# A change to a kernel

A Trainium2 kernel in raw Bass. Each change is traced through the code before it is run; then its result is given, and at the end why.

## The inputs

From the reference program:

~~~python
kernel_name = 'mk_decoder_preln_d1_seqx_r8_3b52e6'
~~~

The reference program's inputs, by name, type and shape:

~~~text
x: float32 [16, 64, 256]
ctx_512: float32 [16, 64, 64]
L0_attn_wq_codes: float32 [256, 2048]
L0_attn_wq_scales: float32 [8, 2048]
L0_attn_bq: float32 [2048]
L0_attn_wk_codes: float32 [256, 2048]
L0_attn_wk_scales: float32 [8, 2048]
L0_attn_bk: float32 [2048]
L0_attn_wv_codes: float32 [256, 2048]
L0_attn_wv_scales: float32 [8, 2048]
L0_attn_bv: float32 [2048]
L0_attn_wo_codes: float32 [2048, 256]
L0_attn_wo_scales: float32 [64, 256]
L0_attn_bo: float32 [256]
L0_xattn_Wq: float32 [2048, 256]
L0_xattn_w_kc_q: float32 [16, 128, 192]
L0_xattn_w_kc_kv: float32 [16, 128, 64]
L0_xattn_W_qr: float32 [16, 192, 64]
L0_xattn_W_kr: float32 [16, 64, 64]
L0_xattn_Wo: float32 [256, 2048]
L0_ffn_Wg: float32 [16, 256]
L0_ffn_W1: float32 [16, 176, 256]
L0_ffn_W3: float32 [16, 176, 256]
L0_ffn_W2: float32 [16, 256, 176]
L0_ffn_Ws1: float32 [352, 256]
L0_ffn_Ws3: float32 [352, 256]
L0_ffn_Ws2: float32 [256, 352]
~~~

## The kernel

This version passes the check below. Parts that the changes do not touch are left out, as marked.

~~~python
from contextlib import ExitStack
import concourse.bass as bass
from concourse import mybir
F = mybir.dt.float32
R = mybir.dt.float32r
ALU = mybir.AluOpType
ACT = mybir.ActivationFunctionType
AX = mybir.AxisListType.X
NT = 8
NH = 16
NU = 18
INV_SQRT_D = 128.0 ** -0.5
NE = 16
NB = 47
NF = NE
# ... lines 16 to 27 left out
BY_TANH = 8
DIRECT = 4
RINGED = (6, 2)
BLOCKS_OF = [min(NF + 4 * t + 3, NB - DIRECT) for t in range(NT)]
# ... lines 32 to 38 stand in the diff
        if s + 2 < NB:
# ... lines 40 to 70 stand in the diff
        ("values", 0, 2), ("outs", 0, 0), ("parts", 0, 2), ("weights_qk", 2, None), ("v", 1, 2),
        ("values", 0, 3), ("norm", 0, (4, 5)), ("v_out", 1, 2), ("parts", 0, 3), ("v", 1, 3), ("v_out", 1, 3),
        ("scales", 2, 1), ("scales", 2, 2), ("outs", 0, 1), ("scores", 1), ("weights_v", 2),
        ("center", 0, (4, 5)), ("context_turn",), ("outs", 0, 2), ("probs", 1), ("qk", 2, 0), ("exp", 1),
        ("qk", 2, 1), ("qk", 2, 2), ("qk", 2, 3), ("turn", 1, 0), ("v", 2, 0), ("turn", 1, 1), ("values", 1, 0),
# ... lines 76 to 116 left out
def middle():
    yield from [
# ... lines 119 to 185 left out
        ("low", 13, 1), ("block_back", 10), ("block_hidden", 12), ("block_turn", 14), ("low", 14, 0),
        ("low", 14, 1), ("block_back", 11), ("block_down", 9), ("low", 15, 0), ("expert", 15), ("fetch", 19),
        ("block_back", 12), ("block_turn", 15), ("block_hidden", 13), ("block_down", 10), ("low", 15, 1),
        ("block_hidden", 14), ("block_down", 11), ("fetch", 20), ("block_down", 12), ("block_back", 13),
        ("block_turn", 16), ("fetch", 21), ("block_hidden", 15), ("block_down", 13), ("block_turn", 17),
# ... lines 191 to 205 stand in the diff
        yield from step
    yield ("finish",)
ORDER = list(stage_order())
# ... lines 209 to 221 left out
    def wait_ge(self, sem, n):
        if n > self.seen.get(sem.name, 0):
            self.eng.wait_ge(sem, n)
            self.seen[sem.name] = n
class Banks:
    def __init__(self, ap, sem):
        self.ap = [ap[:, 512 * b:512 * b + 512] for b in range(8)]
        self.full = [sem(f"bank{b}_full") for b in range(8)]
        self.drained = [sem(f"bank{b}_drained") for b in range(8)]
        self.turn, self.fills, self.slot = [0] * 8, [0] * 8, {}
        self.lent, self.second = {}, {}
    def place(self, b, *name, steps=1):
        self.turn[b] += 1
        self.fills[b] += steps
        self.slot[name] = b, self.turn[b], self.fills[b]
        return self.ap[b], self.turn[b] - 1
# ... lines 238 to 242 left out
    def two(self, *name):
        return self.slot[name][0], self.second[name]
    def of(self, *name):
        return self.ap[self.slot[name][0]]
# ... lines 247 to 249 left out
    def filled(self, *name):
        b, _, n = self.slot[name]
        return self.full[b], n
    def emptied(self, *name):
        b, n, _ = self.slot[name]
        return self.drained[b], n
    def drain(self, *name):
        return self.drained[self.slot[name][0]]
def b3(t2, c):
    return t2.rearrange("p (a c) -> p a c", c=c)
# ... lines 260 to 264 left out
def program(nc, x, codes, scl, woc, wos, bq, bk, bv, bo, tabs, cks, plan, empty, kvc, wqr, wkr, kckv, wot,
            wqx, kcq, wg, w13, w2, ex, out):
    with ExitStack() as ctx:
        def sem(name):
            return ctx.enter_context(nc.semaphore(name))
        def at(name, offset, shape, dt=F):
            return nc.alloc_sbuf_tensor_at(name, shape, dt, offset=offset)
        ofs = [(nc.sbuf_base + 31) // 32 * 32]
# ... lines 273 to 280 left out
        xs = keep("xs", [128, NT, 256])
        yv_at = ofs[0]
        xTh = keep("xTh", [128, 2, 1024], R)
        xTl = keep("xTl", [128, 2, 1024], R)
# ... lines 285 to 292 stand in the diff
        bks = keep("bks", [128, NH])
        bvs = keep("bvs", [128, NH])
        cksb = keep("cksb", [128, 2, 64])
        rowb = keep("rowb", [128, 256])
        bv2 = keep("bv2", [128, NH, 2], R)
        bst = keep("bst", [128, 4, 8])
        half = keep("half", [128, 1])
        eps = keep("eps", [128, 1])
        rst = keep("rst", [128, 4])
# ... lines 302 to 311 left out
        xh = keep("xh", [128, 4, 256])
        cst = keep("cst", [128, 221])
        bias_rows = [cksb[0:2, :, :].rearrange("p a s -> p (a s)"), cst[0:2, 0:128]]
        MF = ofs[0]
        raw = [at(f"raw{i}", MF + 12288 * i, [128, 3, 2, 512]) for i in range(2)]
# ... lines 317 to 319 left out
        W = at("W", R1, [128, 2, 3, 2048], R)
        Ah = at("Ah", R1, [128, 2, 2, 1536], R)
        Al = at("Al", R1 + 24576, [128, 2, 2, 1536], R)
        R2 = R1 + 49152
        R3 = R2 + 36864
# ... lines 325 to 342 left out
        def corner(k):
            def take(name, shape, dt=F):
                size = 4
                for d in shape[1:]:
                    size *= d
                size = (size + 31) // 32 * 32
                assert spare[2 * k] + size <= spare[2 * k + 1]
                spare[2 * k] += size
                return at(name, spare[2 * k] - size, shape, dt)
# ... lines 352 to 355 left out
        one, spent = corner(3)("one", [128, 1]), corner(3)("spent", [128, 4])
# ... lines 357 to 363 left out
        yv = [at(f"yv{i}", yv_at + 4096 * i, [128, 4, 256]) for i in range(4)]
        wo = at("wo", R2, [128, NH, 256], R)
        S2 = R2 + 16384
        sclB = at("sclB", S2, [128, 3, 2, 512])
        wor = at("wor", S2 + 12288, [128, 4, 256])
        wob = at("wob", S2 + 16384, [128, 4, 256])
# ... lines 370 to 391 left out
        PT = [at(f"PT{i}", R3 + 32768 + 2048 * i, [128, 512]) for i in range(2)]
        OTh = [at(f"OTh{i}", R3 + 36864 + 2048 * i, [128, 512], R) for i in range(2)]
        OTl = [at(f"OTl{i}", R3 + 40960 + 2048 * i, [128, 512], R) for i in range(2)]
        qP = [at("qP0", R3, [128, 8, 512]), at("qP1", R2 + 16896, [128, 8, 512])]
        tt = [at(f"tt{i}", R3 + 16384 + 2048 * i, [128, 512]) for i in range(4)]
# ... lines 397 to 405 stand in the diff
            size = 4 * shape[1]
            ring[0] += n * size
            assert ring[0] <= sm_end
# ... lines 409 to 422 left out
        rows_of = nc.dram_tensor("rows_of_experts", (SPARE + 128, ROW), F).ap()
        parts_of = nc.dram_tensor("parts_of_tokens", (4 * 1024, 256), F).ap()
        tri128 = cst[:, 0:128]
        late, thr, list_at, weight_at = cst[:, 128:128 + NL], cst[:, 160:168], cst[:, 168:169], cst[:, 169:170]
        dst_id = cst[:, 173:205].bitcast(i32)
        count16 = cst[:, 205:221]
# ... lines 429 to 440 stand in the diff
        d_ex = [sem(f"expert{i}_in") for i in range(NE)]
        d_scat = [sem(f"tile{t}_out") for t in range(NT)]
# ... lines 443 to 451 stand in the diff
        s_mx, s_exp, s_sum, s_rs = sem("row_max"), sem("exp"), sem("row_sum"), sem("row_inverse")
        s_pb, s_match = sem("probs"), sem("matches")
        s_ot_hi, s_outs, s_x2, s_xb = sem("ot_hi"), sem("outs"), sem("x2"), sem("x_bias")
        s_kvt, s_kv2 = sem("kv_turned"), sem("kv2")
# ... lines 456 to 464 left out
        s_bsl, s_bx_hi, s_bt_hi, s_one = (sem(n) for n in ("bsilu", "bx_hi", "bt_hi", "one"))
        s_sum4 = sem("sum4")
        s_sl, s_sl2, s_gt_hi, s_y = sem("silu"), sem("silu2"), sem("gt_hi"), sem("y")
# ... lines 468 to 478 stand in the diff
            return [b3(t[:, 512 * n:512 * n + 512], 64) for n in range(2)]
        def by_side(t):
# ... lines 481 to 490 left out
        def tensor_program():
# ... lines 492 to 500 left out
            def take(*name, steps=1):
                b = ring.pop(0)
                ring.append(b)
                free(b)
                return b, ps.place(b, *name, steps=steps)[0]
            def warm(n):
# ... lines 507 to 516 stand in the diff
                g, hq = divmod(c, 4)
                for i in range(4):
                    te.wait_ge(*ps.emptied("xT", 0, 4 * g + i))
                te.wait_ge(*wqk(hq, h))
                for m in range(2):
                    b, ap = take("qk", c, h, m)
                    n = 0
                    for kt in range(2):
                        for xp in (xTh, xTl):
                            mm = pe.matmul(ap, W[:, kt, m, 512 * hq + 128 * h:512 * hq + 128 * h + 128],
                                           xp[:, kt, 512 * g:512 * g + 512], start=(n == 0), stop=(n == 3))
                            n += 1
                    mm.then_inc(ps.full[b], 1)
            def v(c, i):
# ... lines 531 to 536 stand in the diff
                    for xp in (xTh, xTl):
                        mm = pe.matmul(ap, xp[:, kt, 128 * t:128 * t + 128], W[:, kt, 2, 512 * hq:512 * hq + 512],
                                       start=(n == 0), stop=(n == 3))
                        n += 1
                mm.then_inc(ps.full[b], 1)
            def scores(c):
                for h in range(4):
                    for m in range(2):
                        te.wait_ge(*ps.emptied("qk", c, h, m))
# ... lines 546 to 567 left out
            def values(c, i):
# ... lines 569 to 574 left out
                else:
                    two = ring[0:2]
# ... lines 577 to 611 left out
            def bias():
# ... lines 613 to 674 left out
            def quarters(g, q, first):
                k, (n0, n1) = 12 * g + 3 * q, (("lat", g, 2 * q + n) for n in range(2))
                tiles = [rp[(k + i) % 6] for i in range(3)]
                parts = (((n0, 0, 0, 0), (n0, 0, 1, 1), (n1, 1, 2, 1), (n1, 1, 3, 2)) if first else
# ... lines 679 to 830 left out
            def piece(b, o, size):
                return EW[:, weights[b] + o:weights[b] + o + size] if b < NF else EW[:, bass.ds(weights[b] + o, size)]
            def block_hidden(b):
# ... lines 834 to 850 left out
            def block_back(b):
# ... lines 852 to 856 left out
                pe.transpose(ap[:, 128:256], bgg[b % 2][:, 128:256], ident[:, :]).then_inc(ps.full[4 + b % 2], 1)
            def block_down(b):
# ... lines 859 to 866 left out
                pe.matmul(ap[:, 0:256], hi[:, 128:256], piece(b, 2176, 256), start=False,
                          stop=True).then_inc(ps.full[6 + b % 2], 1)
            def direct(k):
                b = NB - DIRECT + k
                ap, free = ps.place(1, "direct", k)
                if k == 0:
                    te.wait_ge(ps.drained[1], free)
# ... lines 874 to 888 stand in the diff
                    "query_weights": query_weights, "rotate": rotate, "latents": latents,
                    "latents_end": latents_end,
# ... lines 891 to 893 left out
                    "block_turn": block_turn, "block_hidden": block_hidden, "block_back": block_back,
                    "block_down": block_down}
            for name, *where in ORDER:
                if name in part:
                    part[name](*where)
# ... lines 899 to 908 stand in the diff
                    sc_.wait_ge(*ps.filled("v", 3 + 4 * (t // 4), 3))
                if s == 2:
                    sc_.wait_ge(*ps.emptied("lat", t // 4, 7))
                act(xTh[:, :, 128 * t:128 * t + 128], b3(ps.of("xT", s, t)[:, 0:256], 128),
                    ACT.Copy).then_inc(s_xT_hi, 1)
            def qk(c, h):
                i = 4 * (c % 4) + h
                sc_.wait_ge(d_cst, 48)
                if c > 0:
                    sc_.wait_ge(*ps.filled("s", c - 1, 1))
                sc_.wait_ge(*ps.filled("qk", c, h, 0))
                act(qT[:, h, :], ps.of("qk", c, h, 0), ACT.Identity,
                    bias=bqs[:, i:i + 1]).then_inc(ps.drain("qk", c, h, 0), 1)
                if h < 3:
                    sc_.wait_ge(*ps.filled("qk", c, h, 1))
                    act(kT[:, h, :], ps.of("qk", c, h, 1), ACT.Identity,
                        bias=bks[:, i:i + 1]).then_inc(ps.drain("qk", c, h, 1), 1)
            def v_out(c, i):
                if i % 2 == 0:
# ... lines 928 to 930 left out
                    act(V[:, i, :], ps.of("v", c, i), ACT.Copy).then_inc(ps.drain("v", c, i), 1)
            def exp(c):
                for n in range(2):
                    sc_.wait_ge(*ps.emptied("s", c, n))
                    part_ = by_bank(sm)[n]
                    act(part_, part_, ACT.Exp, scale=INV_SQRT_D).then_inc(s_exp, 1)
            def turn(c, i):
                sc_.wait_ge(*ps.filled("turn", c, i))
                sc_.wait_ge(s_ptz, 2)
# ... lines 940 to 946 left out
                act(dst[64:128, :, 1:4:2, :], src[64:128], ACT.Copy).then_inc(ps.drain("turn", c, i), 1)
            def parts(c, i):
                sc_.wait_ge(*ps.filled("pv", c, i))
                sc_.wait_ge(s_outs, 4 * c + i - 1)
                for of, src in values_of(c, i):
# ... lines 952 to 957 stand in the diff
                        ACT.Copy).then_inc(ps.drain("kv", q), 1)
            def query_key_blocks():
                sc_.wait_ge(s_wv_pool, 3)
                for pair in range(2):
                    for odd in range(2):
                        sc_.wait_ge(*ps.filled("mb", 2 * pair + odd))
                        act(Mb[:, 2 * pair:2 * pair + 2, odd, :, :].rearrange("p q k c -> p q (k c)"),
                            b3(ps.of("mb", 2 * pair + odd), 256), ACT.Copy).then_inc(ps.drain("mb", 2 * pair + odd), 1)
            def out_blocks():
                for q in range(4):
                    sc_.wait_ge(*ps.filled("fb", q))
                    act(Fb[:, 2 * q:2 * q + 2, :], b3(ps.of("fb", q), 256), ACT.Copy).then_inc(ps.drain("fb", q), 1)
            def query_weights(m):
                for h in (2 * m, 2 * m + 1):
                    sc_.wait_ge(*ps.filled("aw", h))
                    sc_.wait_ge(*ps.filled("v", 7, 3))
                    act(Ah[:, :, :, 96 * h:96 * h + 96],
                        ps.of("aw", h)[:, 0:384].rearrange("p (k a d) -> p k a d", k=2, a=2),
                        ACT.Copy).then_inc(s_aw_hi, 1)
# ... lines 977 to 984 left out
            def cross_exp(t):
                for n in range(2):
                    sc_.wait_ge(*ps.emptied("cs", t, n))
                    part_ = by_side(sm_of(t))[n]
# ... lines 989 to 1005 left out
            def route(n, part):
                if part == 0:
                    some = GROUPS[n][1]
                    sc_.wait_ge(*ps.emptied("lg", n))
                    part_ = work[n > 0].ex_l[:, 0:some, :]
# ... lines 1011 to 1037 left out
            def hidden(t):
                for u in range(2):
# ... lines 1040 to 1042 left out
                    act(sl[t % 2][:, u, :], ps.of("h", t, u)[:, 0:176], ACT.Tanh if t < BY_TANH else ACT.Silu,
                        scale=0.5 if t < BY_TANH else 1.0).then_inc(s_sl, 1)
            def turn_hidden(t):
# ... lines 1046 to 1048 left out
                act(gTh[t % 2][:, :], ps.of("gt", t)[:, 0:384], ACT.Copy).then_inc(s_gt_hi, 1)
            def block_turn(b):
# ... lines 1051 to 1053 left out
                act(xgh[b % 2][:, :], ps.of("bx", b)[:, 0:256], ACT.Copy).then_inc(s_bx_hi, 1)
            def block_hidden(b):
# ... lines 1056 to 1059 left out
            def block_back(b):
# ... lines 1061 to 1063 left out
                act(bth[b % 2][:, :], ps.of("bt", b)[:, 0:256], ACT.Copy).then_inc(s_bt_hi, 1)
            def block_down(b):
                sc_.wait_ge(*ps.filled("by", b))
                if b >= 4:
# ... lines 1068 to 1074 stand in the diff
                    "split2": split2, "copies": copies, "expert_in": expert_in, "expert": expert, "hidden": hidden,
                    "turn_hidden": turn_hidden, "block_turn": block_turn, "block_hidden": block_hidden,
                    "block_back": block_back, "block_down": block_down}
            for name, *where in ORDER:
                if name in part:
                    part[name](*where)
        def vector_program():
            ve = Engine(nc.vector)
            tt_, ts_, red = nc.vector.tensor_tensor, nc.vector.tensor_scalar, nc.vector.tensor_reduce
            copy, stt = nc.vector.tensor_copy, nc.vector.scalar_tensor_tensor
            def norm(s, tiles):
# ... lines 1086 to 1092 stand in the diff
                        ve.wait_ge(*ps.emptied("co", t))
                    nc.vector.bn_stats(bst[:, t % 4, 0:6], xs[:, t, :]).then_inc(s_bn, 1)
# ... lines 1095 to 1100 stand in the diff
                    tt_(bst[:, t % 4, 7:8], bst[:, t % 4, 7:8], eps[:, :], ALU.add).then_inc(s_var, 1)
            def center(s, tiles):
# ... lines 1103 to 1108 stand in the diff
                    elif s > 0:
                        ve.wait_ge(*ps.filled("xT", s - 1, t + 4))
                    if s == 2 and t >= 4:
# ... lines 1112 to 1127 stand in the diff
                else:
                    ve.wait_ge(d_head_scl, 16)
                    part_ = sclB[:, 0:2, :, 256:512]
                nc.vector.stream_shuffle(part_, part_, [0] * 32).then_inc(s_scl, 1)
            def weights_qk(hq, h):
                if hq != 1:
                    return
# ... lines 1135 to 1148 stand in the diff
                    ve.wait_ge(d_cst, 48)
                    if c > 0:
                        ve.wait_ge(*ps.filled("s", c - 1, 1))
                    ve.wait_ge(*ps.filled("qk", c, h, 1))
                    ts_(kT[:, h, :], ps.of("qk", c, h, 1), bks[:, i:i + 1], None,
                        ALU.add).then_inc(ps.drain("qk", c, h, 1), 1)
            def v_out(c, i):
                if i % 2 == 1:
# ... lines 1157 to 1159 left out
                    copy(V[:, i, :], ps.of("v", c, i)).then_inc(ps.drain("v", c, i), 1)
# ... lines 1161 to 1169 left out
            def scores(c):
# ... lines 1171 to 1189 left out
            def parts(c, i):
# ... lines 1191 to 1194 left out
            def bias():
# ... lines 1196 to 1208 left out
            def rows(g):
# ... lines 1210 to 1282 left out
            def route(n, part):
                t0, some = GROUPS[n]
                r, a, k, w = 11 * n, slice(0, some), t0, work[n > 0]
                def wide(ap, size):
                    return ap.unsqueeze(2).to_broadcast([128, some, size])
# ... lines 1288 to 1401 left out
            def mix(t):
                for u in range(2):
                    b = ps.of("h", t, u)
                    part_ = sl[t % 2][:, u, :]
# ... lines 1406 to 1414 left out
            def turn_low(t):
                ve.wait_ge(s_gt_hi, t + 1)
                tt_(gTl[t % 2][:, :], ps.of("gt", t)[:, 0:384], f32(gTh[t % 2][:, :]),
                    ALU.subtract).then_inc(ps.drain("gt", t), 1)
            def add_shared(t):
                ve.wait_ge(*ps.filled("y", t))
                tt_(xs[:, t, :], ps.of("y", t)[:, 0:256], xs[:, t, :], ALU.add).then_inc(ps.drain("y", t), 1)
            def block_turn(b):
                ve.wait_ge(s_bx_hi, b + 1)
                tt_(xgl[b % 2][:, :], ps.of("bx", b)[:, 0:256], f32(xgh[b % 2][:, :]),
                    ALU.subtract).then_inc(ps.drain("bx", b), 1)
            def block_hidden(b):
# ... lines 1427 to 1429 left out
                tt_(bgg[b % 2][:, 0:176], bsl[b % 2][:, :], ps.of("bh", b)[:, 176:352],
                    ALU.mult).then_inc(ps.drain("bh", b), 1)
            def block_back(b):
                ve.wait_ge(s_bt_hi, b + 1)
                src, hi = ps.of("bt", b), bth[b % 2]
# ... lines 1435 to 1441 stand in the diff
                    tt_(y4[:, 0:2, :], y4[:, 0:2, :], y4[:, 2:4, :], ALU.add).then_inc(s_sum4, 1)
                elif piece == 1:
                    ve.wait_ge(s_sum4, n + 1)
                    tt_(xs[:, t, :], y4[:, 0, :], xs[:, t, :], ALU.add).then_inc(s_sum4, 1)
                else:
                    ve.wait_ge(s_sum4, n + 2)
                    tt_(xs[:, t, :], y4[:, 1, :], xs[:, t, :], ALU.add).then_inc(s_y, 1)
            def match(k):
# ... lines 1450 to 1452 left out
                if k >= 2:
                    ve.wait_ge(*ps.filled("direct", k - 2))
                ts_(row_token[:, k:k + 1], xg[b % NX][:, 256:257].bitcast(i32), 2, None,
                    ALU.arith_shift_right).then_inc(s_match, 1)
                ve.wait_ge(s_match, 3 * k + 1)
                copy(row_tokenf[:, k:k + 1], row_token[:, k:k + 1]).then_inc(s_match, 1)
                ve.wait_ge(s_match, 3 * k + 2)
# ... lines 1460 to 1467 stand in the diff
                    "cross_norm": cross_norm, "cross_out": cross_out, "pad": pad, "ready": ready, "route": route,
                    "dispatch": dispatch, "table": table, "low": low, "mix": mix, "turn_low": turn_low,
                    "add_shared": add_shared, "block_turn": block_turn,
                    "block_hidden": block_hidden, "block_back": block_back, "total": total}
            for name, *where in ORDER:
                if name in part:
                    part[name](*where)
# ... lines 1475 to 1496 stand in the diff
                    op = tt_(kvu[:, :, a:a + 32], kvr[:, :, b:b + 32],
                             cksb[:, 1, a:a + 32].unsqueeze(1).to_broadcast([128, 16, 32]), ALU.mult)
                op.then_inc(s_kvt, 1)
                po.wait_ge(s_kvt, 1)
                po.wait_ge(s_kvz, 1)
                for q in range(2):
# ... lines 1503 to 1510 stand in the diff
                if hq == 0 and h >= 2:
                    po.wait_ge(d_head, 16)
                po.wait_ge(d_raw[hq % 2][0], 16 * (hq // 2 + 1))
                po.wait_ge(s_scl, 1 if hq == 0 and h < 2 else wide(hq, 0))
                lo, hi = (0, 512) if h is None else (128 * h, 128 * h + 128)
                tt_(W[:, :, 0:2, 512 * hq + lo:512 * hq + hi],
                    raw[hq % 2][:, 0:2, :, lo:hi].rearrange("p m k c -> p k m c"),
                    sclB[:, 0:2, :, lo:hi].rearrange("p m k c -> p k m c"), ALU.mult).then_inc(s_wqk_pool, 1)
            def weights_v(hq):
                if hq < 1:
                    return
                po.wait_ge(d_raw[hq % 2][1], 16 * (hq // 2 + 1))
                po.wait_ge(s_scl, wide(hq, 1))
                tt_(W[:, :, 2:3, 512 * hq:512 * hq + 512], raw[hq % 2][:, 2:3, :, :].rearrange("p m k c -> p k m c"),
                    sclB[:, 2:3, :, :].rearrange("p m k c -> p k m c"),
                    ALU.mult).then_inc(s_wv_pool, 1)
            def weights_wo(hq):
                po.wait_ge(d_wor, 16 * (hq + 1))
                po.wait_ge(s_scl, wide(hq, 2))
                tt_(wo[:, 4 * hq:4 * hq + 4, :], wor[:, :, :], wob[:, :, :], ALU.mult).then_inc(s_wo_pool, 1)
# ... lines 1531 to 1557 left out
            def low(i, part=None):
# ... lines 1559 to 1561 left out
                po.wait_ge(s_ex_hi, i + 1)
                tt_(EW[:, o + 1216:o + 2432], exr[i][:, :], f32(EW[:, o:o + 1216]), ALU.subtract).then_inc(s_ex_pool, 1)
            def scatter(t, of=(0, 1, 2, 3)):
                n = [k for k, (t0, some) in enumerate(GROUPS) if t0 <= t < t0 + some][0]
                po.wait_ge(d_clear, 160)
                po.wait_ge(s_pos, n + 1)
                po.wait_ge(s_meta, 2 * sum(GROUPS[n]))
                po.wait_ge(s_copies, t + 1)
# ... lines 1570 to 1573 left out
            def block_down(b):
                if b >= NB - DIRECT:
                    return
                po.wait_ge(*ps.emptied("by", b))
# ... lines 1578 to 1584 stand in the diff
                if name in part:
                    part[name](*where)
        def sync_program():
            sp = Engine(nc.sync)
            dma = nc.sync.dma_start
            def scales_in(hq, k):
                to, of = ((sclB[0:128:32, 0:2, :, :], scl[hq][:, 0:2, :, :]), (sclB[0:128:32, 2:3, :, :], scl[hq][:, 2:3, :, :]),
# ... lines 1592 to 1621 stand in the diff
                if hq == 2:
                    dma(tab[:, :, :, :], tabs).then_inc(d_tab, 16)
                    dma(rowb[:, :], bo.partition_broadcast(128)).then_inc(d_tab, 16)
            def query_key_blocks():
                sp.wait_ge(*wo_(3))
                sp.wait_ge(*wv(3))
                dma(Mq[:, :, :], wqr).then_inc(d_mw, 16)
                dma(Mk[:, :, :], wkr).then_inc(d_mw, 16)
                sp.wait_ge(s_xb, 1)
                dma(cst[:, :], plan[:, 0:221]).then_inc(d_plan, 16)
            def out_blocks():
                sp.wait_ge(*ps.filled("mb", 3))
                dma(Fk[:, :, :], kckv).then_inc(d_fw, 16)
                dma(Fo[:, :, :], wot).then_inc(d_fw, 16)
                sp.wait_ge(*ps.filled("fb", 3))
                dma(wgr[:, :, :], wg).then_inc(d_fw, 16)
# ... lines 1638 to 1649 left out
            def clear(k):
                if k < 8:
                    part_ = rows_of[2048 * k:2048 * k + 2048, :].rearrange("(p j) c -> p (j c)", p=128)
# ... lines 1653 to 1671 left out
            def fetch(b):
                if b == 0:
                    for t in range(NT):
                        sp.wait_ge(d_scat[t], 64)
                    sp.wait_ge(*ps.filled("xT", 2, 7))
                if b == NX:
                    dma(token7[:, :], plan[:, 221:349]).then_inc(d_plan, 16)
                if b >= NX:
                    sp.wait_ge(d_yb[b % NX], 16 * (b // NX))
                if b < NF:
                    row = CAP * b
                    dma(xg[b % NX][:, :], rows_of[row:row + 128, :]).then_inc(d_xg[b % NX], 16)
                    return
                sp.wait_ge(*ps.emptied("table"))
# ... lines 1686 to 1688 left out
                dma(xg[b % NX][:, :], rows_of[bass.ds(row, 128), :]).then_inc(d_xg[b % NX], 16)
            def results(t):
                last = BLOCKS_OF[t] - 1
                for i in range(max(0, last + 1 - NX), last + 1):
                    sp.wait_ge(d_yb[i % NX], 16 * (i // NX + 1))
                if t < 4:
# ... lines 1695 to 1706 stand in the diff
            def finish():
                sp.wait_ge(d_out, 16 * STORES)
            load_first()
            part = {"load_w": load_w, "query_key_blocks": query_key_blocks, "out_blocks": out_blocks,
# ... lines 1711 to 1780 left out
        for rows, tile in enumerate(((0, 1, 2, 2)[n], (0, 0, 1, 2)[n])):
# ... lines 1782 to 1826 left out
~~~

## The check

Each version is built for the chip and then run in the instruction-level simulator with its race detector on. The run must end, and the outputs must be finite and agree with the reference within bounds. A version can fail by a data race, a semaphore race, a deadlock, NaN or inf, wrong values, a read of memory that it has not written, or a refusal by the build. The simulator fills memory that was never written with NaN and refuses most reads of bytes that still belong to an earlier tile.

## Change 1, to the kernel above

~~~diff
--- before.py
+++ after.py
@@ -32,7 +32,7 @@
 STORES = 5
 MIDDLE_TO = 16
 def block_order():
-    for s in range(MIDDLE_TO, NB - 1):
+    for s in range(MIDDLE_TO, NB + 2):
         step = []
         if s + AHEAD < NB:
             step += [("fetch", s + AHEAD)]
@@ -40,31 +40,33 @@
             step += [("block_turn", s + 2)]
         if s < NB:
             step += [("block_hidden", s)]
+        if s >= NB - DIRECT + 3:
+            step += [("direct", s - (NB - DIRECT + 3))]
         if 1 <= s <= NB:
             step += [("block_back", s - 1)]
         if s >= 2:
             step += [("block_down", s - 2)]
-        for t in range(NT - 2):
-            if s == BLOCKS_OF[t] + 3:
+        if s == NB + 1:
+            step += [("direct", DIRECT - 1)]
+        for t in range(NT - 1):
+            if s == min(BLOCKS_OF[t] + 3, NB + 1):
                 step += [("results", t)]
             for k in range(3):
                 if t < 6 and s == BLOCKS_OF[t] + 5 + k:
                     step += [("total", t, k)]
                     if k == 2 and t % 2 == 1:
                         step += [("store", t - 1, 2)]
-        for k in range(2):
+        if s == NB - 1:
+            step += [("results", 7)]
+        for k in range(DIRECT):
             if s == NB - DIRECT + k + 1:
                 step += [("match", k)]
         yield step
-    yield [("results", 6), ("results", 7), ("store", 4, 2)]
-    yield [("block_hidden", NB - 1), ("block_back", NB - 2), ("block_down", NB - 3), ("block_back", NB - 1)]
-    yield [("direct", 0), ("match", 2), ("block_down", NB - 2), ("direct", 1), ("match", 3), ("block_down", NB - 1)]
-    yield [("direct", 2), ("direct", 3), ("total", 5, 2)]
-    yield [("planes", 0), ("planes", 1)] + [("total", 6, k) for k in range(3)] + [("add_direct",)]
+    yield [("add_direct",)] + [("total", 6, k) for k in range(3)] + [("total", 7, k) for k in range(3)]
     yield [("store", 6, 1), ("store", 7, 1)]
 def rounds():
     yield from [
-        ("scales", 1, 1), ("weights_v", 1), ("scores", 0), ("load_w", 2), ("qk", 1, 0), ("qk", 1, 1),
+        ("scales", 1, 1), ("weights_v", 1), ("context",), ("scores", 0), ("load_w", 2), ("qk", 1, 0), ("qk", 1, 1),
         ("probs", 0), ("weights_wo", 1), ("exp", 0), ("qk", 1, 2), ("qk", 1, 3), ("turn", 0, 0), ("turn", 0, 1),
         ("v_out", 1, 0), ("scales", 1, 2), ("v", 1, 0), ("values", 0, 0), ("parts", 0, 0), ("turn", 0, 2),
         ("values", 0, 1), ("v", 1, 1), ("parts", 0, 1), ("v_out", 1, 1), ("turn", 0, 3), ("scales", 2, 0),
@@ -191,15 +193,15 @@
         ("block_back", 14),
     ]
 def stage_order():
-    yield from [("norm", 0, (0, 1, 2, 3)), ("scales", 0, 0, 0), ("center", 0, (0, 1, 2, 3)), ("warm", 30)]
-    yield from [("norm_turn", 0, t) for t in range(4)]
-    yield from [("scales", 0, 0, 1)] + [("weights_qk", 0, h) for h in range(4)]
-    yield from [("warm", 8), ("scales", 0, 1), ("weights_v", 0)]
-    yield from [("scales", 0, 2), ("context",), ("weights_wo", 0), ("load_w", 1)]
+    yield from [("warm", 12), ("spread",), ("norm", 0, (0, 1)), ("norm", 0, (2, 3)), ("clean",), ("center", 0, (0,)),
+                ("center", 0, (1,)), ("center", 0, (3,)), ("warm", 6), ("weights_v", 0), ("norm_turn", 0, 0),
+                ("warm", 4), ("norm_turn", 0, 1), ("center", 0, (2,)), ("warm", 4), ("v", 0, 0), ("scales", 0, 0, 0),
+                ("norm_turn", 0, 2), ("norm_turn", 0, 3), ("weights_qk", 0, 0), ("weights_qk", 0, 1), ("v", 0, 1),
+                ("v_out", 0, 0), ("v_out", 0, 1), ("scales", 0, 0, 1), ("v", 0, 2), ("v", 0, 3), ("v_out", 0, 2),
+                ("v_out", 0, 3), ("weights_qk", 0, 2), ("weights_qk", 0, 3), ("scales", 0, 2), ("load_w", 1),
+                ("scales", 1, 0), ("weights_wo", 0)]
     yield from [("qk", 0, h) for h in range(4)]
-    yield from [("scales", 1, 0), ("weights_qk", 1, None)]
-    for i in range(4):
-        yield from [("v", 0, i), ("v_out", 0, i)]
+    yield ("weights_qk", 1, None)
     yield from rounds()
     yield from middle()
     for step in block_order():
@@ -285,8 +287,10 @@
         ident = keep("ident", [128, 128])
         kv_at = ofs[0]
         kv1 = keep("kv1", [128, 16, 128])
+        sclB1 = at("sclB1", kv_at, [128, 2, 2, 512])
         kv2 = keep("kv2", [128, 16, 128])
         tab = keep("tab", [128, 3, 4, 64])
+        sclV = at("sclV", ofs[0], [4, 2, 512])
         sm = keep("sm", [128, 1024])
         sm_end = ofs[0]
         bqs = keep("bqs", [128, NH])
@@ -397,9 +401,9 @@
         rp = [at(f"rp{i}", (R3 + 24576 if i < 3 else R2 - 12288) + 4096 * i, [128, 2, 512]) for i in range(6)]
         PX = at("PX", R3 + 36864, [128, 2, 8, 64])
         CT = at("CT", R3 + 40960, [128, 8, 128])
-        kvr = at("kvr", R3 + 32768, [128, 16, 64])
-        kvt = at("kvt", R3 + 36864, [128, 16, 64])
-        kvu = at("kvu", R3 + 40960, [128, 16, 64])
+        kvr = at("kvr", R2 + 8192, [128, 16, 64])
+        kvt = at("kvt", R2 + 12288, [128, 16, 64])
+        kvu = at("kvu", R3 + 28672, [128, 16, 64])
         assert R3 + 45056 <= nc.sbuf_usable_end
         ring = [kv_at]
         def turn_by_turn(name, n, shape, dt=F):
@@ -429,12 +433,13 @@
         psum = nc.alloc_psum_tensor("psum", [128, 4096], F)
         ps = Banks(psum, sem)
         s_ident, s_half, s_kvz, s_ptz = (sem(n) for n in ("ident", "half", "kv_zero", "pt_zero"))
-        d_x, d_cst, d_kvr = [sem("x0_in"), sem("x1_in")], sem("bias_in"), sem("kv_in")
+        d_x, d_cst, d_kvr = [sem("x01_in"), sem("x23_in"), sem("x47_in")], sem("bias_in"), sem("kv_in")
         d_tab, d_head, d_head_scl = sem("tables_in"), sem("codes0_heads23_in"), sem("scales0_heads23_in")
         s_clean, s_clean_pool = sem("scales_zero"), sem("scales_zero_by_pool")
         d_raw = [[sem(f"codes{i}_qk_in"), sem(f"codes{i}_v_in")] for i in range(2)]
         d_scl = [sem("scales_qk_in"), sem("scales_v_in"), sem("scales_wo_in")]
         s_scl = sem("scales_wide")
+        d_scl1, s_xh_act = sem("scales1_qk_in"), sem("xhat_by_act")
         d_wor = sem("wo_in")
         d_mw, d_fw, d_aw = sem("m_in"), sem("f_in"), [sem("aw0_in"), sem("aw1_in")]
         d_shared, d_plan, d_clear = sem("shared_in"), sem("plan_in"), sem("cleared")
@@ -443,9 +448,8 @@
         d_xg = [sem(f"block{i}_in") for i in range(NX)]
         d_yb = [sem(f"parts{i}_out") for i in range(NX)]
         d_yv = [sem(f"parts_in{i}") for i in range(4)]
-        d_yv7 = [d_yv[3], sem("parts_in7_late")]
         d_out = sem("stored")
-        s_wqk_dve, s_wv_dve = sem("wqk_by_dve"), sem("wv_by_dve")
+        s_wqk_dve = sem("wqk_by_dve")
         s_wqk_pool, s_wv_pool, s_wo_pool = sem("wqk_by_pool"), sem("wv_by_pool"), sem("wo_by_pool")
         s_bn, s_mv, s_var, s_rstd, s_xh, s_xT_hi = (sem(n) for n in ("bn", "mean_var", "var_eps", "rstd", "xhat",
                                                                      "xT_hi"))
@@ -468,11 +472,11 @@
         def wqk(hq, h):
             return (s_wqk_pool, 1 + h) if hq == 0 else (s_wqk_dve, 1) if hq == 1 else (s_wqk_pool, hq + 3)
         def wv(hq):
-            return (s_wv_dve, 1) if hq == 0 else (s_wv_pool, hq)
+            return ps.emptied("scales_v", 1) if hq == 0 else (s_wv_pool, hq)
         def wo_(hq):
             return s_wo_pool, hq + 1
         def wide(hq, k):
-            return 3 * hq + k + 2
+            return 3 * hq + k + 1 if hq > 0 else 3 if k == 2 else 2
         def sm_of(t):
             return sm2 if t in (4, 6) else sm
         def by_bank(t):
@@ -507,10 +511,20 @@
                 te.wait_ge(s_ident, 2)
                 for _ in range(n):
                     pe.transpose(ps.ap[7][:, 0:128], ident[:, :], ident[:, :])
+            def spread():
+                rows = ident[0:4, 0:4].unsqueeze(2).to_broadcast([4, 4, 32])
+                te.wait_ge(s_ident, 2)
+                te.wait_ge(d_scl[1], 16)
+                for kt in range(2):
+                    b, ap = take("scales_v", kt)
+                    pe.matmul(ap, rows, sclV[:, kt, :], start=True, stop=True).then_inc(ps.full[b], 1)
             def norm_turn(s, t):
                 b, ap = take("xT", s, t)
                 te.wait_ge(s_ident, 2)
-                te.wait_ge(s_xh, 8 * s + t + 1)
+                if s == 0 and t in (1, 3):
+                    te.wait_ge(s_xh_act, t + 1)
+                else:
+                    te.wait_ge(s_xh, 8 * s + t + 1)
                 pe.transpose(ap[:, 0:128], xh[:, t % 4, 0:128], ident[:, :])
                 pe.transpose(ap[:, 128:256], xh[:, t % 4, 128:256], ident[:, :]).then_inc(ps.full[b], 1)
             def qk(c, h):
@@ -531,6 +545,7 @@
                 g, hq = divmod(c, 4)
                 t = 4 * g + i
                 te.wait_ge(*wv(hq))
+                te.wait_ge(*ps.emptied("xT", 0, t))
                 b, ap = take("v", c, i)
                 n = 0
                 for kt in range(2):
@@ -874,15 +889,8 @@
                 te.wait_ge(s_match, 3 * k + 3)
                 te.wait_ge(*ps.emptied("by", b))
                 pe.matmul(ap[:, 0:256], match_[k % 2][:, :], yb[b % 4][:, :], start=(k == 0),
-                          stop=False).then_inc(ps.full[1], 1)
-            def planes(piece):
-                te.wait_ge(d_yv7[piece], 16 * (2 - piece))
-                for k in (2 * piece, 2 * piece + 1):
-                    mm = pe.matmul(ps.ap[1][:, 0:256], ident[:, :], yv[3][:, k, :], start=False, stop=(k == 3))
-                if piece == 1:
-                    ps.place(1, "planes")
-                    mm.then_inc(ps.full[1], 1)
-            part = {"direct": direct, "planes": planes, "warm": warm, "norm_turn": norm_turn, "qk": qk, "v": v, "scores": scores, "turn": turn,
+                          stop=(k == DIRECT - 1)).then_inc(ps.full[1], 1)
+            part = {"direct": direct, "warm": warm, "spread": spread, "norm_turn": norm_turn, "qk": qk, "v": v, "scores": scores, "turn": turn,
                     "values": values, "outs": outs, "context_turn": context_turn, "bias": bias,
                     "bias_row": bias_row,
                     "query_key_blocks": query_key_blocks, "out_blocks": out_blocks,
@@ -899,10 +907,19 @@
         def scalar_program():
             sc_ = Engine(nc.scalar)
             act = nc.scalar.activation
+            nc.scalar.dma_start(sclV[:, :, :], scl[0][:, 2, :, :]).then_inc(d_scl[1], 16)
             sc_.wait_ge(s_clean, 1)
             nc.scalar.dma_start(sclB[0:128:32, 0:2, :, 0:256], scl[0][:, 0:2, :, 0:256]).then_inc(d_scl[0], 16)
             for dst, src in ((bqs[:, :], bq), (bks[:, :], bk), (bvs[:, :], bv)):
                 nc.scalar.dma_start(dst, src).then_inc(d_cst, 16)
+            def center(s, tiles):
+                for t in tiles:
+                    if s > 0 or t not in (1, 3):
+                        continue
+                    sc_.wait_ge(s_rstd, t + 1)
+                    act(xh[:, t, :], xs[:, t, :], ACT.Identity, bias=bst[:, t, 0:1]).then_inc(s_xh_act, 1)
+                    sc_.wait_ge(s_xh_act, t)
+                    act(xh[:, t, :], xh[:, t, :], ACT.Copy, scale=rst[:, t:t + 1]).then_inc(s_xh_act, 1)
             def norm_turn(s, t):
                 sc_.wait_ge(*ps.filled("xT", s, t))
                 if s == 1:
@@ -952,6 +969,7 @@
                     op = act(by_batch(OTh[i % 2][:, :])[of], src, ACT.Copy)
                 op.then_inc(s_ot_hi, 1)
             def context_turn():
+                sc_.wait_ge(s_wqk_dve, 1)
                 for q in range(4):
                     sc_.wait_ge(*ps.filled("kv", q))
                     act(kv1[:, 4 * q:4 * q + 4, :], b3(ps.of("kv", q), 128),
@@ -1068,7 +1086,7 @@
                     sc_.wait_ge(d_yb[(b - 4) % NX], 16 * ((b - 4) // NX + 1))
                 act(yb[b % 4][:, :], ps.of("by", b)[:, 0:256], ACT.Copy,
                     scale=xg[b % NX][:, 257:258]).then_inc(ps.drain("by", b), 1)
-            part = {"norm_turn": norm_turn, "qk": qk, "v_out": v_out, "exp": exp, "turn": turn, "parts": parts,
+            part = {"center": center, "norm_turn": norm_turn, "qk": qk, "v_out": v_out, "exp": exp, "turn": turn, "parts": parts,
                     "context_turn": context_turn, "query_key_blocks": query_key_blocks, "out_blocks": out_blocks,
                     "query_weights": query_weights, "latents_end": latents_end, "cross_exp": cross_exp,
                     "cross_turn": cross_turn, "cross_values": cross_values, "route": route, "split13": split13,
@@ -1086,7 +1104,7 @@
                 k = 8 * s + 1
                 for t in tiles:
                     if s == 0:
-                        ve.wait_ge(d_x[t // 4], 16)
+                        ve.wait_ge(d_x[min(t // 2, 2)], 16)
                     elif s == 1:
                         ve.wait_ge(s_x2, t + 1)
                     else:
@@ -1095,6 +1113,13 @@
                 for t in tiles:
                     ve.wait_ge(s_bn, k + t)
                     nc.vector.bn_aggr(bst[:, t % 4, 6:8], bst[:, t % 4, 0:6]).then_inc(s_mv, 1)
+                if s == 0 and tiles[0] < 4:
+                    t, two = tiles[0], slice(tiles[0], tiles[0] + 2)
+                    ve.wait_ge(s_mv, k + t + 1)
+                    ts_(bst[:, t + 1, 0:1], bst[:, t + 1, 6:7], -1.0, None, ALU.mult)
+                    ve.wait_ge(s_half, 2)
+                    tt_(bst[:, two, 7], bst[:, two, 7], eps[:, :].to_broadcast([128, 2]), ALU.add).then_inc(s_var, 2)
+                    return
                 for t in tiles:
                     ve.wait_ge(s_mv, k + t)
                     ve.wait_ge(s_half, 2)
@@ -1103,6 +1128,8 @@
                 k = 8 * s + 1
                 for t in tiles:
                     i = t % 4
+                    if s == 0 and t in (1, 3):
+                        continue
                     ve.wait_ge(s_rstd, k + t)
                     if t >= 4:
                         ve.wait_ge(*ps.filled("xT", s, t - 4))
@@ -1112,16 +1139,20 @@
                         ve.wait_ge(s_copies, t - 3)
                     stt(out=xh[:, i, :], in0=xs[:, t, :], scalar=bst[:, i, 6:7],
                         in1=rst[:, i:i + 1].to_broadcast([128, 256]), op0=ALU.subtract,
-                        op1=ALU.mult).then_inc(s_xh, 1)
+                        op1=ALU.mult).then_inc(s_xh, 2 if s == 0 and t in (0, 2) else 1)
             def norm_turn(s, t):
                 ve.wait_ge(s_xT_hi, 8 * s + t + 1)
                 tt_(xTl[:, :, 128 * t:128 * t + 128], b3(ps.of("xT", s, t)[:, 0:256], 128),
                     f32(xTh[:, :, 128 * t:128 * t + 128]), ALU.subtract).then_inc(ps.drain("xT", s, t), 1)
             nc.vector.memset(sclB[:, 0:2, :, 0:256], 0.0).then_inc(s_clean, 1)
+            nc.vector.memset(sclB1[:, 0:1, :, :], 0.0).then_inc(s_clean, 1)
             def scales(hq, k, piece=None):
                 part_ = (sclB[:, 0:2, :, :], sclB[:, 2:3, :, :], wob[:, :, :])[k]
-                if piece is None:
-                    ve.wait_ge(d_scl[k], 16 * (hq + 1))
+                if (hq, k) == (1, 0):
+                    ve.wait_ge(d_scl1, 16)
+                    part_ = sclB1[:, :, :, :]
+                elif piece is None:
+                    ve.wait_ge(d_scl[k], 16 * (hq + (k > 0)))
                 elif piece == 0:
                     ve.wait_ge(d_scl[0], 16)
                     part_ = sclB[:, 0:2, :, 0:256]
@@ -1135,14 +1166,15 @@
                 ve.wait_ge(d_raw[hq][0], 16)
                 ve.wait_ge(s_scl, wide(hq, 0))
                 tt_(W[:, :, 0:2, 512:1024], raw[1][:, 0:2, :, :].rearrange("p m k c -> p k m c"),
-                    sclB[:, 0:2, :, :].rearrange("p m k c -> p k m c"), ALU.mult).then_inc(s_wqk_dve, 1)
+                    sclB1[:, :, :, :].rearrange("p m k c -> p k m c"), ALU.mult).then_inc(s_wqk_dve, 1)
             def weights_v(hq):
                 if hq > 0:
                     return
                 ve.wait_ge(d_raw[0][1], 16)
-                ve.wait_ge(s_scl, wide(0, 1))
-                tt_(W[:, :, 2:3, 0:512], raw[0][:, 2:3, :, :].rearrange("p m k c -> p k m c"),
-                    sclB[:, 2:3, :, :].rearrange("p m k c -> p k m c"), ALU.mult).then_inc(s_wv_dve, 1)
+                for kt in range(2):
+                    ve.wait_ge(*ps.filled("scales_v", kt))
+                    tt_(W[:, kt, 2, 0:512], raw[0][:, 2, kt, :], ps.of("scales_v", kt),
+                        ALU.mult).then_inc(ps.drain("scales_v", kt), 1)
             def qk(c, h):
                 if h == 3:
                     i = 4 * (c % 4) + h
@@ -1435,7 +1467,7 @@
                 tt_(btl[b % 2][:, :], src[:, 0:128], f32(hi[:, 0:128]), ALU.subtract)
                 tt_(hi[64:128, 128:256], src[0:64, 128:256], f32(hi[0:64, 128:256]), ALU.subtract).then_inc(ps.drain("bt", b), 1)
             def total(t, piece):
-                y4, n = yv[t % 4], 2 * t
+                y4, n = yv[t % 4], 2 * t + (t >= 6)
                 if piece == 0:
                     ve.wait_ge(*ps.emptied("y", t))
                     ve.wait_ge(d_yv[t % 4], 16 * (t // 4 + 1))
@@ -1460,8 +1492,8 @@
                 ts_(match_[k % 2][:, :], token7[:, :], row_tokenf[:, k:k + 1], None, ALU.is_equal).then_inc(s_match, 1)
             def add_direct():
                 ve.wait_ge(*ps.emptied("y", 7))
-                ve.wait_ge(*ps.filled("planes"))
-                tt_(xs[:, 7, :], ps.ap[1][:, 0:256], xs[:, 7, :], ALU.add).then_inc(s_y, 1)
+                ve.wait_ge(*ps.filled("direct", DIRECT - 1))
+                tt_(xs[:, 7, :], ps.ap[1][:, 0:256], xs[:, 7, :], ALU.add).then_inc(s_sum4, 1)
             part = {"match": match, "add_direct": add_direct, "norm": norm, "center": center, "norm_turn": norm_turn, "scales": scales, "weights_qk": weights_qk,
                     "weights_v": weights_v, "qk": qk, "v_out": v_out, "scores": scores, "probs": probs, "parts": parts, "bias": bias, "bias_row": bias_row, "rows": rows,
                     "query_weights": query_weights, "rotate": rotate, "gate": gate, "cross_scores": cross_scores,
@@ -1475,22 +1507,31 @@
         def gpsimd_program():
             po = Engine(nc.gpsimd)
             tt_ = nc.gpsimd.tensor_tensor
-            nc.gpsimd.memset(sclB[:, 0:2, :, 256:512], 0.0).then_inc(s_clean_pool, 1)
             nc.gpsimd.memset(ident[:, :], 0.0).then_inc(s_ident, 1)
             po.wait_ge(s_ident, 1)
             nc.gpsimd.affine_select(out=ident[:, :], in_=ident[:, :], compare_op=ALU.not_equal, fill=1.0, base=0,
                                     pattern=[[-1, 128]], channel_multiplier=1).then_inc(s_ident, 1)
-            nc.gpsimd.memset(sclB[:, 2:3, :, :], 0.0).then_inc(s_clean_pool, 1)
-            nc.gpsimd.memset(wob[:, :, :], 0.0).then_inc(s_clean_pool, 1)
+            nc.gpsimd.memset(sclB[:, 0:2, :, 256:512], 0.0).then_inc(s_clean_pool, 1)
             nc.gpsimd.memset(half[:, :], -0.5).then_inc(s_half, 1)
             nc.gpsimd.memset(eps[:, :], 1e-5).then_inc(s_half, 1)
-            nc.gpsimd.memset(kv2[:, :, :], 0.0).then_inc(s_kvz, 1)
+            nc.gpsimd.memset(wob[:, :, :], 0.0).then_inc(s_clean_pool, 1)
+            nc.gpsimd.memset(sclB1[:, 1:2, :, :], 0.0).then_inc(s_clean_pool, 1)
+            def clean():
+                nc.gpsimd.memset(sclB[:, 2:3, :, :], 0.0).then_inc(s_clean_pool, 1)
+                for i in range(2):
+                    nc.gpsimd.memset(PT[i][:, :], 0.0).then_inc(s_ptz, 1)
             def norm(s, tiles):
                 po.wait_ge(s_half, 1)
+                if s == 0 and tiles[0] < 4:
+                    two = slice(tiles[0], tiles[0] + 2)
+                    po.wait_ge(s_var, tiles[0] + 2)
+                    tt_(rst[:, two], bst[:, two, 7], half[:, :].to_broadcast([128, 2]), ALU.pow).then_inc(s_rstd, 2)
+                    return
                 for t in tiles:
                     po.wait_ge(s_var, 8 * s + t + 1)
                     tt_(rst[:, t % 4:t % 4 + 1], bst[:, t % 4, 7:8], half[:, :], ALU.pow).then_inc(s_rstd, 1)
             def context():
+                nc.gpsimd.memset(kv2[:, :, :], 0.0).then_inc(s_kvz, 1)
                 po.wait_ge(d_kvr, 32)
                 tt_(kvt[:, :, :], kvr[:, :, :], cksb[:, 0, :].unsqueeze(1).to_broadcast([128, 16, 64]), ALU.mult)
                 for a, b in ((0, 32), (32, 0)):
@@ -1503,8 +1544,6 @@
                     lo, hi = 64 * q, 64 * q + 64
                     tt_(kv2[lo:hi, :, lo:hi], kvt[lo:hi, :, :], kvu[lo:hi, :, :], ALU.add).then_inc(s_kv2, 1)
                     po.wait_ge(s_kv2, q + 1)
-                for i in range(2):
-                    nc.gpsimd.memset(PT[i][:, :], 0.0).then_inc(s_ptz, 1)
             def weights_qk(hq, h):
                 if hq == 1:
                     return
@@ -1578,7 +1617,7 @@
                 to = bass.IndirectOffsetOnAxis(ap=xg[b % NX][:, 256:257].bitcast(i32), axis=0)
                 nc.gpsimd.indirect_dma_start(out=parts_of, out_offset=to, in_=yb[b % 4][:, :],
                                              in_offset=None, bounds_check=4 * 1024 - 1, oob_is_err=False).then_inc(d_yb[b % NX], 16)
-            part = {"norm": norm, "context": context, "weights_qk": weights_qk, "weights_v": weights_v,
+            part = {"clean": clean, "norm": norm, "context": context, "weights_qk": weights_qk, "weights_v": weights_v,
                     "weights_wo": weights_wo, "bias_row": bias_row, "rotate": rotate, "split13": split13, "split2": split2,
                     "low": low, "scatter": scatter, "block_down": block_down}
             for name, *where in ORDER:
@@ -1592,30 +1631,35 @@
                           (wob[0:128:32, :, :], wos[hq]))[k]
                 dma(to, of).then_inc(d_scl[k], 16)
             def load_first():
-                dma(xs[:, 0:4, :], x[:, 0:4, :]).then_inc(d_x[0], 16)
-                dma(raw[0][:, 0:2, :, 0:256], codes[0][:, 0:2, :, 0:256]).then_inc(d_raw[0][0], 16)
+                for n in range(2):
+                    dma(xs[:, 2 * n:2 * n + 2, :], x[:, 2 * n:2 * n + 2, :]).then_inc(d_x[n], 16)
+                dma(raw[0][:, 2:3, :, :], codes[0][:, 2:3, :, :]).then_inc(d_raw[0][1], 16)
                 sp.wait_ge(s_clean_pool, 1)
                 dma(sclB[0:128:32, 0:2, :, 256:512], scl[0][:, 0:2, :, 256:512]).then_inc(d_head_scl, 16)
+                dma(raw[0][:, 0:2, :, 0:256], codes[0][:, 0:2, :, 0:256]).then_inc(d_raw[0][0], 16)
                 dma(raw[0][:, 0:2, :, 256:512], codes[0][:, 0:2, :, 256:512]).then_inc(d_head, 16)
                 sp.wait_ge(s_clean_pool, 3)
-                scales_in(0, 1)
-                dma(raw[0][:, 2:3, :, :], codes[0][:, 2:3, :, :]).then_inc(d_raw[0][1], 16)
+                sp.wait_ge(s_clean, 2)
                 scales_in(0, 2)
-                dma(wor[:, :, :], woc[0]).then_inc(d_wor, 16)
+                dma(sclB1[0:128:32, :, :, :], scl[1][:, 0:2, :, :]).then_inc(d_scl1, 16)
             def load_w(hq):
                 if hq >= 2:
                     sp.wait_ge(*wv(hq - 2))
                 dma(raw[hq % 2][:, 0:2, :, :], codes[hq][:, 0:2, :, :]).then_inc(d_raw[hq % 2][0], 16)
                 if hq == 1:
+                    dma(wor[:, :, :], woc[0]).then_inc(d_wor, 16)
+                dma(raw[hq % 2][:, 2:3, :, :], codes[hq][:, 2:3, :, :]).then_inc(d_raw[hq % 2][1], 16)
+                if hq == 1:
+                    sp.wait_ge(s_clean_pool, 4)
+                    scales_in(1, 1)
                     dma(kvr[:, :, :], kvc).then_inc(d_kvr, 16)
                     dma(cksb[:, :, :], cks).then_inc(d_kvr, 16)
-                dma(raw[hq % 2][:, 2:3, :, :], codes[hq][:, 2:3, :, :]).then_inc(d_raw[hq % 2][1], 16)
-                if hq == 1:
-                    dma(xs[:, 4:8, :], x[:, 4:8, :]).then_inc(d_x[1], 16)
-                sp.wait_ge(*wqk(hq - 1, 3))
-                scales_in(hq, 0)
-                sp.wait_ge(*wv(hq - 1))
-                scales_in(hq, 1)
+                    dma(xs[:, 4:8, :], x[:, 4:8, :]).then_inc(d_x[2], 16)
+                else:
+                    sp.wait_ge(*wqk(hq - 1, 3))
+                    scales_in(hq, 0)
+                    sp.wait_ge(*wv(hq - 1))
+                    scales_in(hq, 1)
                 sp.wait_ge(*wo_(hq - 1))
                 scales_in(hq, 2)
                 dma(wor[:, :, :], woc[hq]).then_inc(d_wor, 16)
@@ -1695,12 +1739,8 @@
                     sp.wait_ge(*ps.filled("y", 7))
                 else:
                     sp.wait_ge(s_y, t - 3)
-                planes = parts_of[512 * t:512 * t + 512, :].rearrange("(p k) c -> p k c", k=4)
-                if t < 7:
-                    dma(yv[t % 4][:, :, :], planes).then_inc(d_yv[t % 4], 16)
-                    return
-                for n in range(2):
-                    dma(yv[3][:, 2 * n:2 * n + 2, :], planes[:, 2 * n:2 * n + 2, :]).then_inc(d_yv7[n], 16)
+                dma(yv[t % 4][:, :, :], parts_of[512 * t:512 * t + 512, :].rearrange("(p k) c -> p k c", k=4)
+                    ).then_inc(d_yv[t % 4], 16)
             def store(t, n):
                 sp.wait_ge(s_y, t + n)
                 dma(out[:, t:t + n, :], xs[:, t:t + n, :]).then_inc(d_out, 16)
~~~

### Trace

1. Hunks in order.
- block_order: the range grows to NB+2, `direct`, `match` and `results` 6 and 7 move into the steps, `planes` goes.
- rounds/stage_order: new head order; `context` moves into rounds; `spread` and `clean` are new.
- SBUF: `sclB1` on `kv1`, `sclV` on `sm`, and `kvr`/`kvt`/`kvu` moved.
- Semaphores: `d_x` becomes three; `d_scl1` and `s_xh_act` are new; `d_yv7` and `s_wv_dve` are gone.
- `wv`, `wide`: new values. PE: `spread`, a new `v` wait, `planes` removed.
- ACT: DMA of `sclV` on `d_scl[1]`, `center` for tiles 1 and 3, a wait in `context_turn`.
- DVE: paired norm, centre increments of 2, `sclB1` in `scales`, PSUM operand in `weights_v`, `total` and `add_direct` counts.
- Pool: memsets reordered, `clean`, paired pow. SP: loads reordered, single `results` DMA.

2. Tail order. NB=47, DIRECT=4, and `BLOCKS_OF` is 19, 23, 27, 31, 35, 39, 43, 43. `direct` 0, 1, 2 fall at s=46, 47, 48, and 3 at the end of 48. `match` k falls at s=44..47. `direct(0)` needs "by" 43, issued at s=45; `direct(1)` needs 44, issued at 46; `direct(2)` needs 45, issued at 47; `direct(3)` follows `block_down(46)` at 48. `match(2)` at 46 waits for `direct(0)`, which does not need it. No cycle is seen. `results` 6 and 7 come at s=46, after blocks up to 42, whose downs end at s=44.

3. Tail counts. Totals 0 to 5 give `s_sum4` 12; `add_direct` makes 13. For t=6, n=13: piece 0 makes 14, which is n+1; piece 1 makes 15, which is n+2. For t=7, n=15: 16 and 17. `add_direct` writes `xs[:, 7, :]`, and total 7 waits for 16, which covers that write. `s_y` reaches 7 and 8, as `store(6,1)` and `store(7,1)` ask. `d_yv[3]` reaches 32 with `results(7)`, issued after `s_y` is 4, so its two DMAs are ordered. STORES remains 5 (0, 2, 4, 6, 7). The accumulating group ends at k=3 with `stop`, and `filled("direct", 3)` replaces the planes wait. This closes.

4. Paired norm. `s_mv` is awaited at t+2, i.e. 2 and 4; `s_var` and `s_rstd` go 2, 4. Pool awaits 2 and 4. The negated mean in `bst[:, t + 1, 0:1]` is written after `bn_aggr` finished and before the `tt_` that raises `s_var`; DVE is strict FIFO per the Trainium skill (TensorE page), and ACT learns of it through Pool. ACT tile 1 awaits `s_rstd` 2, raises `s_xh_act` to 1, awaits 1, raises it to 2; tile 3 uses 4, 3, 3, 4. PE awaits 2 and 4. DVE raises `s_xh` 2 then 4, so tile 2's wait of 3 and tile 4's wait of 5 keep their meaning. Later `norm(0,(4,5))` rewrites `bst[:, 1]`: DVE has by then passed `s_xT_hi` 2, which ACT raised after its centre reads.

5. `spread`. Is the operand legal and right? K=4 and M=4·32=128; output row p is `sclV[p // 32]`, the value a shuffle of quadrant row 0 would have given. Each output is 512 fp32, one bank. `sclV` has 4096 bytes per partition on `sm`, which is written only after later PE work. `weights_v(0)` takes one PSUM input per instruction, legal. `emptied("scales_v", 1)` follows kt=0 on the same engine. `warm` writes bank 7; its last call comes after four takes, as before the change, so the ring has not moved further under it.

6. `s_scl` order: (0,0,0) 1, (0,0,1) 2, (0,2) 3, (1,0) 4, (1,1) 5, (1,2) 6, (2,0) 7. `wide` gives 2, 3, 4, 5, 6, 7 in agreement.

7. Clearing. `s_clean_pool`: 1 is the upper half of `sclB[0:2]`, 2 `wob`, 3 `sclB1[1:2]`, 4 `sclB[2:3]`. SP waits 1, then 3 with `s_clean` 2, then 4 before each matching load. All rows are written before the shuffle. `sclB1` is overwritten by `kv1` only after ACT's `sc_.wait_ge(s_wqk_dve, 1)`.

8. Overwrites after removed waits. `load_w(1)` no longer awaits `wqk(0, 3)`. Can `load_w(2)` overwrite `raw[0][:, 0:2]` too early? `load_w(1)` ends with `wo_(0)`, and Pool's `weights_wo(0)` follows all four `weights_qk(0, h)` in ORDER. Closed. `load_w(2)` awaits `wqk(1, 3)` before `load_w(3)` writes `raw[1]`. Closed.

9. Moved context. `kvr` and `kvt` lie in wo rows 8 to 15, written by Pool's later `weights_wo(2)` and `(3)`, after Pool's reads. `kvu` is at R3+28672; the owners declared in the omitted 370 to 391 cannot be seen, so nothing is concluded. PT is cleared before `turn` through `s_ptz` 2.

10. `d_scl[1]`: do its increments stay ordered? First increment: ACT's `nc.scalar.dma_start(sclV[:, :, :], ...).then_inc(d_scl[1], 16)`. First waiter: PE's `te.wait_ge(d_scl[1], 16)`. Second increment: SP's `scales_in(1, 1)` in `load_w(1)`. Its preceding waits are `s_clean_pool` 1, 3 and 4 and `s_clean` 2; the old `sp.wait_ge(*wv(hq - 1))` now stands only in the `else`.

11. Does `s_clean_pool` 4 follow from PE's wait? Pool's `clean` follows its norm (2,3), which awaits `s_var` 4; DVE's norm awaits `d_x[0]`, `d_x[1]`, `s_bn`, `s_mv`, `s_half`. None comes from PE or from `sclV`'s completion. Pool's ident, clearing and norm steps do not await `d_scl[1]` either. So no chain orders the first DMA, or PE's wait of 16, before the SP DMA on the same semaphore.

12. Consequence. The Trainium skill's DMA page says a DMA's 16 comes as separate engine increments and that two DMAs in flight sharing one semaphore let a wait pass before the first has landed. Here PE's 16 can be met by the SP load, or by a mixture, with `sclV` partly stale. In usual timing the ACT DMA is issued first and lands long before, so values may come out right; the unordered pair is there on every schedule. By contrast, `d_scl[0]` and `d_scl[2]` get their second DMA after `s_wqk_dve` and `wo_(0)`, which follow the first waits, and `sclB1` has its own `d_scl1`.

13. Weighing. The tail, the norm counts and the buffer reuse close. The `kvu` placement rests on unseen lines. The one fault shown by printed lines is `d_scl[1]`, with two unordered DMAs and a wait of 16 between them. The forecast is a semaphore race at PE's `spread` wait, with some doubt whether the detector reports a pair far apart in time.

Verdict before the run: it fails with a semaphore race (chance of passing: 37 in 100).

### Result

The version was refused by the build.

~~~text
AssertionError: matmul: the stationary operand (lhsT) lowers to [[128, 4], [1, 4], [0, 32]], which must be a [K, M] pattern with exactly one free dimension (got 3 dims including the partition dim); slice or rearrange lhsT so its free dims merge (the compiler back end: "RHS AP can only have one free dimension")
  line 1863, in kernel: program(nc, out=out, **aps)
  line 1756, in program: tensor_program()
  line 906, in tensor_program: part[name](*where)
  line 520, in spread: pe.matmul(ap, rows, sclV[:, kt, :], start=True, stop=True).then_inc(ps.full[b], 1)
~~~

## Trying a fix

The message rejects the stationary operand at line 520 in `spread`. `ident[0:4, 0:4].unsqueeze(2).to_broadcast([4, 4, 32])`, added by the change, lowers to `[[128, 4], [1, 4], [0, 32]]`: four partitions, then two free dimensions whose steps 1 and 0 cannot merge. The stationary operand may have one. The repair can supply the same 4 by 128 values contiguously. Pool can copy them once into 512 bytes under `tab`, whose DMA in `load_w(2)` follows `wv(0)`, hence both matmuls; no space is added. The other printed stationary operands have one free dimension. `spread` also carries the fault of trace steps 10 to 12: SP's second DMA on `d_scl[1]` is unordered against PE's wait for 16. A wait on `wv(0)` before `scales_in(1, 1)` orders it.

~~~diff
--- before.py
+++ after.py
@@ -290,4 +290,5 @@
         sclB1 = at("sclB1", kv_at, [128, 2, 2, 512])
         kv2 = keep("kv2", [128, 16, 128])
+        spreader = at("spreader", ofs[0], [4, 128])
         tab = keep("tab", [128, 3, 4, 64])
         sclV = at("sclV", ofs[0], [4, 2, 512])
@@ -513,10 +514,9 @@
                     pe.transpose(ps.ap[7][:, 0:128], ident[:, :], ident[:, :])
             def spread():
-                rows = ident[0:4, 0:4].unsqueeze(2).to_broadcast([4, 4, 32])
-                te.wait_ge(s_ident, 2)
+                te.wait_ge(s_ident, 3)
                 te.wait_ge(d_scl[1], 16)
                 for kt in range(2):
                     b, ap = take("scales_v", kt)
-                    pe.matmul(ap, rows, sclV[:, kt, :], start=True, stop=True).then_inc(ps.full[b], 1)
+                    pe.matmul(ap, spreader[:, :], sclV[:, kt, :], start=True, stop=True).then_inc(ps.full[b], 1)
             def norm_turn(s, t):
                 b, ap = take("xT", s, t)
@@ -1512,4 +1512,7 @@
             nc.gpsimd.affine_select(out=ident[:, :], in_=ident[:, :], compare_op=ALU.not_equal, fill=1.0, base=0,
                                     pattern=[[-1, 128]], channel_multiplier=1).then_inc(s_ident, 1)
+            po.wait_ge(s_ident, 2)
+            nc.gpsimd.tensor_copy(b3(spreader[:, :], 32),
+                                  ident[0:4, 0:4].unsqueeze(2).to_broadcast([4, 4, 32])).then_inc(s_ident, 1)
             nc.gpsimd.memset(sclB[:, 0:2, :, 256:512], 0.0).then_inc(s_clean_pool, 1)
             nc.gpsimd.memset(half[:, :], -0.5).then_inc(s_half, 1)
@@ -1652,4 +1655,5 @@
                 if hq == 1:
                     sp.wait_ge(s_clean_pool, 4)
+                    sp.wait_ge(*wv(0))
                     scales_in(1, 1)
                     dma(kvr[:, :, :], kvc).then_inc(d_kvr, 16)
~~~

The matmul now reads a plain [4, 128] tile, so this refusal should go. `s_ident` reaches 3; its third increment follows the two that older waits of 2 count, so they stay safe. `wv(0)` needs `spread`, the v codes and earlier DVE work, none of which awaits the later part of `load_w(1)`, so no cycle is seen. The remaining risk is a hidden fault, chiefly `kvu` over left-out owners or bank use around `warm`. Chance of passing: 70 in 100.

The patched version passed the check.

The run confirms that the build accepts the operand and that the check passes; the patched version was not run on a chip. The patch cures the fault and keeps the change. The `wv(0)` wait was not tested alone. It holds back the scale load and SP's later loads in `load_w(1)` until the Vector engine's `weights_v(0)`; a semaphore of its own for the `sclV` load would make that wait unnecessary, but this was not tried.

## Why change 1 failed

The deciding rule comes from the message: a stationary operand is a [K, M] pattern with one free dimension. A copy may read this broadcast view, as the patched version shows, while a matmul's stationary side may not, because the view's two free dimensions do not merge. Before the change there was no `spread`, and the printed matmuls took plain slices.

The second rule, for `d_scl[1]`, is that an increment not counted by a wait must be ordered after the wait or after the increments that it counted. Before the change, `sp.wait_ge(*wv(hq - 1))` supplied that order.

On a chip. The build refuses this version, so no program exists and nothing reaches a chip.

The trace in hindsight. Step 5 went wrong. It asked whether the operand was legal, then checked only sizes and values: "K=4 and M=4·32=128", the row mapping and the bank. It assumed that this broadcast view may serve as a stationary operand. Writing `rows` as step and count pairs shows two free dimensions that do not merge.

Steps 10 to 12 named a second fault, two unordered DMAs on `d_scl[1]` around PE's wait. The printed lines of the failing version lack that order, but no run reported a race, since the build stopped first. The patched version has it: `wv(0)` is `ps.emptied("scales_v", 1)`, which the Vector engine raises only after the `spread` matmuls, hence after PE's wait.

Step 13 called this "the one fault shown by printed lines", which is false: the printed `rows` line holds the operand that the build refused.

To carry over. When a change gives a matmul a stationary operand made with `unsqueeze` and `to_broadcast`, write out its step and count pairs and check that the free dimensions merge into one; a correct element count does not show that.
